# A change to a kernel

A Trainium2 kernel in raw Bass. Each change is traced through the code before it is run; then its result is given, and at the end why.

## The inputs

The reference program's inputs, by name, type and shape:

~~~text
x: float32 [6250, 256]
src: int32 [100000]
dst: int32 [100000]
edge_attr_3: float32 [100000, 3]
edge_type_8: int32 [100000]
L0_gnn_W1: float32 [256, 259]
L0_gnn_b1: float32 [256]
L0_gnn_W2: float32 [256, 512]
L1_gnn_weight: float32 [8, 256, 256]
L1_gnn_bias: float32 [256]
L2_gnn_W: float32 [256, 256]
L2_gnn_att_src: float32 [8, 32]
L2_gnn_att_dst: float32 [8, 32]
L2_gnn_bias: float32 [256]
L2_gnn_gamma: float32 [256]
L2_gnn_beta: float32 [256]
L3_gnn_W: float32 [256, 256]
L3_gnn_b: float32 [256]
~~~

## The kernel

This version passes the check below. Parts that the changes do not touch are left out, as marked.

~~~python
from contextlib import ExitStack
import numpy as np
import concourse.bass as bass
from concourse import mybir
F32 = mybir.dt.float32
BF16 = mybir.dt.bfloat16
I32 = mybir.dt.int32
ALU = mybir.AluOpType
ACT = mybir.ActivationFunctionType
AX = mybir.AxisListType
P = 128
D = 256
HEADS, DH = 8, 32
# ... lines 14 to 17 left out
U = 16
REC = 8
PLACE = 7
AW = D + HEADS
# ... lines 22 to 43 left out
    def count(self, t, back=0):
        c = self.size * t[0] + t[1] + 1 - back
        return None if isinstance(c, int) and c <= 0 else c
# ... lines 47 to 74 left out
def wait_count(eng, sem, count):
    if count is not None and not (isinstance(count, int) and count <= 0):
        eng.wait_ge(sem, count)
class Places:
    def __init__(self, eng, values, ring, back, max_val, least=0):
        self.eng, self.ring, self.back, self.max_val, self.least = eng, ring, back, max_val, least
# ... lines 81 to 116 left out
def constants(nc, c, ctx):
# ... lines 118 to 121 left out
    c.ident = sb("ident", [P, P], F32)
# ... lines 123 to 127 left out
    c.before, c.upto = sb("before", [P, P], F32), sb("upto", [P, P], F32)
# ... lines 129 to 132 left out
    with ExitStack() as st:
        sem = lambda name: nc.alloc_semaphore(name)
# ... lines 135 to 137 left out
        def _(pool):
# ... lines 139 to 143 left out
            nc.gpsimd.memset(c.ident[:, :], 0.0).then_inc(made, 1)
# ... lines 145 to 155 left out
            for m in (c.ident, c.ident_bf):
# ... lines 157 to 180 left out
def list_stage(nc, c, edges, other=None, first=0, end=0):
    sh = c.sh
    NB, ND, COLS, NT = sh.NB, sh.ND, sh.COLS, sh.NT
# ... lines 184 to 188 left out
    with ExitStack() as st:
        sb = lambda name, shape, dt=F32: st.enter_context(nc.sbuf_tensor(f"{name}_{kind}", shape, dt))
        sem = lambda name: nc.alloc_semaphore(f"{name}_{kind}")
# ... lines 192 to 255 left out
        def _(dve):
# ... lines 257 to 288 left out
            else:
                nc.vector.tensor_copy(rec_i[:, :, 2], dst_i[:, :])
                link(nc.vector.tensor_scalar(rec_i[:, :, 0], third[:, :], sh.N, None, ALU.mult))
                link(nc.vector.tensor_tensor(rec_i[:, :, 0], rec_i[:, :, 0], dst_i[:, :], ALU.add))
            dve.wait_ge(counted, NB)
            link(nc.vector.tensor_tensor_scan(incl[0:NB, :], allone[0:NB, :], psT[0:NB, 0:COLS], 0.0, ALU.mult, ALU.add))
            nc.vector.tensor_copy(nb[0:NB, :], incl[0:NB, COLS - 1:COLS]).then_inc(ranked, 1)
            if by_dst:
# ... lines 297 to 301 left out
                nc.vector.scalar_tensor_tensor(over[0:NB, :], nt[0:NB, :], float(-P), nb[0:NB, :],
                                               ALU.mult, ALU.add).then_inc(tiled, 1)
# ... lines 304 to 316 left out
            if by_dst:
# ... lines 318 to 321 left out
                for k, (a, z) in enumerate(halves):
                    nc.vector.tensor_scalar(c.tile_base[:, a:z], ps[1 + k][:, 0:z - a], float(P), None, ALU.mult)
                    nc.vector.tensor_scalar(late[:, ahead + a:ahead + z], ps[1 + k][0:1, 0:z - a], float(XW), None, ALU.mult)
                    nc.vector.tensor_scalar(node[:, ahead_node + a:ahead_node + z], ps[1 + k][32:33, 0:z - a], float(2 * HEADS), None, ALU.mult)
                    link(nc.vector.scalar_tensor_tensor(off_f[:, a:z], tile_no[:, a:z], float(P), ps[3 + k][:, 0:z - a],
                                                        ALU.mult, ALU.add))
# ... lines 328 to 332 left out
        def _(pe):
# ... lines 334 to 344 left out
            if by_dst:
# ... lines 346 to 348 left out
                for k, (a, z) in enumerate(halves):
                    nc.tensor.matmul(ps[1 + k][:, 0:z - a], c.ones[0:NB, :], past[0:NB, a:z], start=True, stop=True).then_inc(summed, 1)
                    nc.tensor.matmul(ps[3 + k][:, 0:z - a], over[0:NB, 0:1].to_broadcast([NB, P]), past[0:NB, a:z],
                                     start=True, stop=True).then_inc(summed, 1)
def place_stage(nc, c, edges):
# ... lines 354 to 356 left out
    with ExitStack() as st:
        sb = lambda name, shape, dt=F32: st.enter_context(nc.sbuf_tensor(f"{name}_{kind}", shape, dt))
        sem = lambda name: nc.alloc_semaphore(f"{name}_{kind}")
# ... lines 360 to 387 left out
        def _(pe):
            for d in range(NB):
                wait_count(pe, raised, d - 3)
                ps = psG[d % 4]
                for a, z in col_halves:
                    nc.tensor.matmul(ps[:, a:z], c.digit_of[0:64 + NB, d:d + 1].to_broadcast([64 + NB, P]),
# ... lines 394 to 434 left out
def edge_pass(nc, c, kind, table, width, index_word, mode):
    sh = c.sh
    NT = sh.NT
    base_f, off_i = c.tile_base, c.tile_off
    rec_d = c.rec_dst
    ring = Ring(NT, U)
    lag = LAG[mode]
    nm = f"{mode}_{index_word}_{kind}"
    cols = {"attend": AW, "max": 0}[mode]
    with ExitStack() as st:
        sb = lambda name, shape, dt: st.enter_context(nc.sbuf_tensor(f"{name}_{nm}", shape, dt))
        pt = lambda name, shape=(P, 512): st.enter_context(nc.psum_tensor(f"{name}_{nm}", list(shape), F32))
        sem = lambda name: nc.alloc_semaphore(f"{name}_{nm}")
        rec = sb("recs", [P, U, REC], F32)
        rec_i = rec[:, :, :].bitcast(I32)
        got = sb("got", [P, U, HEADS if mode == "max" else AW], F32)
        hot = sb("hot", [P, U, P], BF16 if mode == "max" else F32)
        rel = sb("rel", [P, 2, 4], F32)
        rels = sem("rels")
        hot_on_act = mode == "attend"
        gap = sb("gap", [P, 2, 4, P], F32) if hot_on_act else None
        gaps = sem("gaps")
        rec_in = [sem(f"rec_in{s}") for s in range(U)]
        row_in = [sem(f"row_in{s}") for s in range(U)]
        hots, sums, added, start = sem("hots"), sem("sums"), sem("added"), sem("start")
        cleared = sem("cleared")
        if mode == "attend":
            hotT = sb("hotT", [P, 4, P], F32)
            z = sb("z", [P, 2, 2, HEADS], F32)
            msg = sb("msg", [P, 8, AW], F32)
# ... lines 465 to 470 stand in the diff
        if mode == "max":
            out_of = sb("out_of", [P, 4, P], BF16)
            diag = sb("diag", [P, 4, HEADS, P], BF16)
            ident4 = sb("ident4", [P, 4, P], BF16)
            top = sb("top", [P, 4, HEADS], F32)
# ... lines 476 to 483 stand in the diff
            n = fours(t) - back
            return None if isinstance(n, int) and n <= 0 else n
        def pair(t):
            return U // 2 * t[0] + t[1] // 2
        def pairs_done(t, back):
            n = pair(t) + 1 - back
            return None if isinstance(n, int) and n <= 0 else n
        block = st.enter_context(nc.Block())
        @block.sync
        def _(sp):
            if mode == "attend":
                sp.dma_start(beta[:, :], row(c.beta_in, D)).then_inc(beta_in, 16)
            gate = Gate(sp, c.passed["sp"])
            offs = Places(nc.sync, off_i, ring, 0, sh.EP - P)
            def step(i, u):
# ... lines 499 to 511 left out
        def _(pool):
# ... lines 513 to 515 left out
            def step(i, u):
                t = ring.at(i, u)
                free = msgs if mode == "attend" else sums
# ... lines 519 to 528 left out
        def _(dve):
# ... lines 530 to 535 left out
            def add(i, u, back):
# ... lines 537 to 545 left out
                wait_count(dve, added, ring.count(t, 1))
                if mode == "max":
# ... lines 548 to 552 left out
                    nc.vector.tensor_tensor(here, here, top[:, k, :], ALU.max).then_inc(added, 1)
                else:
                    here = c.acc[:, :, :].rearrange("p b w -> p (b w)")[:, bass.ds(place, cols)]
                    nc.vector.tensor_tensor(here, here, psS[t[1] % banks][:, 0:cols], ALU.add).then_inc(added, 1)
# ... lines 557 to 565 left out
                    here, base = base, here
                nc.vector.tensor_tensor(rel[:, u // 4 % 2, :], here, base, ALU.subtract).then_inc(rels, 1)
            def one_hot(i, u):
                t = ring.at(i, u)
                if hot_on_act or t is None or u % 4:
                    return
                dve.wait_ge(rels, fours(t))
                iota = c.iota_bf if mode == "max" else c.iota
                nc.vector.tensor_tensor(hot[:, u:u + 4, :], iota[:, :].unsqueeze(1).to_broadcast([P, 4, P]),
                                        rel[:, u // 4 % 2, :].unsqueeze(2).to_broadcast([P, 4, P]), ALU.is_equal).then_inc(hots, 1)
            if mode == "attend":
                def step(i, u):
                    begin(i, u)
                    scores = ring.at(i, u, 6)
                    if scores is not None and not scores[1] % 2:
                        scores = None
                    if scores is not None:
                        k, q = scores[1] // 2 % 2, 3 * pair(scores)
                        n = psN[k][:, 0:4 * HEADS].rearrange("p (t w) -> p t w", t=2)
                        for s_ in (scores[1] - 1, scores[1]):
                            dve.wait_ge(row_in[s_], 16 * (scores[0] + 1))
                        dve.wait_ge(nodes, ring.count(scores))
                        wait_count(dve, ws, pairs_done(scores, 2))
                        nc.vector.tensor_tensor(z[:, k, :, :], n[:, :, 0:HEADS], got[:, scores[1] - 1:scores[1] + 1, D:AW],
                                                ALU.add).then_inc(zchain, 1)
                    if (t := ring.at(i, u, 10)) is not None:
                        dve.wait_ge(ws, pair(t) + 1)
# ... lines 593 to 599 stand in the diff
                                                       ALU.mult, ALU.max).then_inc(zchain, 1)
                    add(i, u, lag)
                    if scores is not None:
                        dve.wait_ge(zchain, q + 2)
                        nc.vector.scalar_tensor_tensor(z[:, k, :, :], z[:, k, :, :], c.peak[:, 0:1], n[:, :, HEADS:2 * HEADS],
                                                       ALU.subtract, ALU.subtract).then_inc(zchain, 1)
                    one_hot(i, u)
                    if isinstance(i, int) and i == 0 and u < sh.NB // OWN:
                        here = c.acc[:, OWN * u:OWN * (u + 1), 0:D].rearrange("p b (h d) -> p b h d", d=DH)
                        nc.vector.tensor_tensor(here, here, c.own[:, OWN * u:OWN * (u + 1), :].unsqueeze(3).to_broadcast(
                            [P, OWN, HEADS, DH]), ALU.mult).then_inc(cleared, 1)
                    if isinstance(i, int) and (i, u) == (0, sh.NB // OWN):
                        nc.vector.tensor_copy(c.acc[:, 0:sh.NB, D:AW], c.own[:, :, :])
                        nc.vector.memset(c.acc[:, sh.NB, :], 0.0).then_inc(cleared, 1)
                def beside(i, u):
# ... lines 615 to 623 left out
            else:
                def step(i, u):
                    begin(i, u)
                    one_hot(i, u)
                    if (t := ring.at(i, u)) is not None:
# ... lines 629 to 631 left out
                        nc.vector.tensor_scalar(out_of[:, k, :], hot[:, u, :], -1.0, BIG, ALU.add, ALU.mult).then_inc(outs_, 1)
                    if (t := ring.at(i, u, 3)) is not None:
# ... lines 634 to 636 left out
                        for h in range(HEADS // 2):
                            last = nc.vector.tensor_scalar(diag[:, k, h, :], c.ident_bf[:, :], got[:, t[1], h:h + 1], None, ALU.mult)
# ... lines 639 to 645 left out
        def _(act):
            def one_hot(i, u):
                if (t := ring.at(i, u)) is not None and u % 4 == 0:
                    act.wait_ge(rels, fours(t))
                    wait_count(act, hots, fours_before(t, 2))
                    for k in range(4):
                        last = nc.scalar.activation(gap[:, u // 4 % 2, k, :], c.iota[:, :], ACT.Abs, bias=rel[:, u // 4 % 2, k:k + 1])
                    last.then_inc(gaps, 1)
                if (t := ring.at(i, u, 1)) is not None and t[1] % 4 == 0:
                    act.wait_ge(gaps, fours(t))
                    wait_count(act, sums, ring.count((t[0], t[1] + 3), U))
                    nc.scalar.activation(hot[:, t[1]:t[1] + 4, :], gap[:, t[1] // 4 % 2, :, :], ACT.Relu,
                                         bias=c.ones[:, 0:1], scale=-1.0).then_inc(hots, 1)
            if mode == "attend":
                def step(i, u):
                    one_hot(i, u)
                    if (t := ring.at(i, u, 7)) is not None and t[1] % 2:
# ... lines 663 to 668 stand in the diff
                        wait_count(act, nodes, ring.count(t, 4))
                        nc.scalar.copy(hotT[:, t[1] % 4, :], psF[t[1] % 2][:, 0:P]).then_inc(hotTs, 1)
                def beside(i, u):
                    if u == 4:
                        wait_count(act, joined, 2 * i)
                        nc.scalar.activation(h[:, 0, :], c.x[:, bass.ds(i, 1), :].rearrange("p a d -> p (a d)"), ACT.Relu,
                                             bias=c.nbias[:, bass.ds(i, 1)], scale=c.rstd[:, bass.ds(i, 1)]).then_inc(hs, 1)
                ring.run_beside(act, step, beside, sh.NB, 7)
            elif mode == "max":
                def step(i, u):
                    if (t := ring.at(i, u, 3)) is not None:
                        k = t[1] % 4
                        act.wait_ge(row_in[t[1]], 16 * (t[0] + 1))
                        wait_count(act, sums, ring.count(t, 4))
                        for h in range(HEADS // 2, HEADS):
                            last = nc.scalar.activation(diag[:, k, h, :], c.ident_bf[:, :], ACT.Copy, scale=got[:, t[1], h:h + 1])
                        last.then_inc(diag_a, 1)
                ring.run(act, step, lag=3)
        @block.tensor
        def _(pe):
            def gather_sum(i, u, back, rows, ready):
                t = ring.at(i, u, back)
                if t is None:
# ... lines 692 to 698 stand in the diff
                def step(i, u):
                    if u == 0:
                        places.load(i)
                    gather_sum(i, u, 11, lambda t: msg[:, t[1] % 8, :],
                               lambda t: [(msgs, ring.count(t))])
                    if (t := ring.at(i, u, NODE_LAG)) is not None:
                        place = places.of(u)
                        pe.wait_ge(hotTs, ring.count(t))
                        done = pairs_done(t, 2)
                        wait_count(pe, zchain, None if done is None else 3 * done)
                        nc.tensor.matmul(psN[t[1] // 2 % 2][:, 2 * HEADS * (t[1] % 2):2 * HEADS * (t[1] % 2 + 1)],
                                         hotT[:, t[1] % 4, :],
                                         c.node[:, :, :].rearrange("p b w -> p (b w)")[:, bass.ds(place, 2 * HEADS)],
                                         start=True, stop=True).then_inc(nodes, 1)
                    if (t := ring.at(i, u)) is not None:
                        pe.wait_ge(hots, fours(t))
                        wait_count(pe, hotTs, ring.count(t, 2))
                        nc.tensor.transpose(psF[u % 2][:, 0:P], hot[:, u, :], c.ident[:, :]).then_inc(turned, 1)
                ring.run(pe, step, lag=11)
            else:
                def step(i, u):
                    if (t := ring.at(i, u, 4)) is not None:
                        k = t[1] % 4
                        ps = psM[k]
                        pe.wait_ge(outs_, ring.count(t))
                        wait_count(pe, tops, ring.count(t, 4))
                        pe.wait_ge(diag_v, ring.count(t))
                        pe.wait_ge(diag_a, ring.count(t))
                        for half in range(2):
                            o = ps[:, 512 * half:512 * half + 512]
                            nc.tensor.matmul(o, out_of[:, k, :], ident4[:, :, :], start=True, stop=False)
                            last = nc.tensor.matmul(o, hot[:, t[1], :], diag[:, k, 4 * half:4 * half + 4, :], start=False, stop=True)
                        last.then_inc(sums, 1)
                ring.run(pe, step, lag=4)
class PairTables:
    def __init__(self, nc, c, kind, st, shared):
        sb = lambda name, shape, dt=F32: st.enter_context(nc.sbuf_tensor(f"{name}_of_{kind}", shape, dt))
        sem = lambda name: nc.alloc_semaphore(f"{name}_of_{kind}")
# ... lines 737 to 747 left out
    def dve(self, dve):
# ... lines 749 to 751 left out
        base_f, table, done = c.pair_base[self.kind], c.pair_table[self.kind], c.done[self.kind]
# ... lines 753 to 770 left out
        link(nc.vector.scalar_tensor_tensor(self.cut[0:NB, :], nb[0:NB, :], 0.0, self.low[0:NB, :], ALU.is_gt, ALU.mult))
# ... lines 772 to 779 left out
        for k, (a, z) in enumerate(self.halves):
            bucket, cuts, ends = self.ps[k][:, 0:z - a], self.ps[2 + k][:, 0:z - a], self.ps[4 + k][:, 0:z - a]
            nc.vector.tensor_scalar(base_f[:, a:z], bucket, float(P), None, ALU.mult)
            nc.vector.tensor_scalar(table[0:1, ahead + a:ahead + z], bucket[0:1, :], float(XW), None, ALU.mult)
            nc.vector.scalar_tensor_tensor(done[:, a:z], ends[0:1, :], 1.0, self.tile_no[0:1, a:z], ALU.add, ALU.add)
            link(nc.vector.tensor_tensor(self.at[:, a:z], self.tile_no[:, a:z], cuts, ALU.subtract))
        nc.vector.tensor_scalar(self.at_i[64:65, :], self.at[64:65, :], most, None, ALU.min)
        nc.vector.tensor_scalar(table[32:33, EARLY:EARLY + NT], self.at[32:33, :], most, float(P), ALU.min, ALU.mult)
# ... lines 788 to 790 left out
        nc.vector.tensor_scalar(table[64:65, ahead_got:ahead_got + NT], self.at_i[64:65, :], float(AW), None,
                                ALU.mult).then_inc(self.told, 1)
    def tensor(self, pe, free):
# ... lines 794 to 801 left out
        for k, (a, z) in enumerate(self.halves):
            nc.tensor.matmul(self.ps[k][:, 0:z - a], c.ones[0:NB, :], self.past[0:NB, a:z], start=True, stop=True)
            nc.tensor.matmul(self.ps[2 + k][:, 0:z - a], self.cut[0:NB, 0:1].to_broadcast([NB, P]), self.past[0:NB, a:z],
                             start=True, stop=True)
            nc.tensor.matmul(self.ps[4 + k][:, 0:z - a], self.cut[0:NB, 0:1].to_broadcast([NB, P]), self.over[0:NB, a:z],
# ... lines 807 to 830 left out
def pair_pass(nc, c, kind, table, width, index_word, mode):
# ... lines 832 to 834 left out
    base_f, words, done = c.pair_base[kind], c.pair_table[kind], c.done[kind]
# ... lines 836 to 840 left out
    with ExitStack() as st:
        sb = lambda name, shape, dt: st.enter_context(nc.sbuf_tensor(f"{name}_{nm}", shape, dt))
        pt = lambda name, shape=(P, 512): st.enter_context(nc.psum_tensor(f"{name}_{nm}", list(shape), F32))
        sem = lambda name: nc.alloc_semaphore(f"{name}_{nm}")
        tile_rec = sb("tile_rec", [P, U, REC], F32)
        rec = sb("recs", [P, U, REC], F32)
        got = sb("got", [P, U, AW], F32)
        hot = sb("hot", [P, U, P], F32)
# ... lines 849 to 852 left out
        landed, rels, hots, sums, added, start, cleared = [
            sem(x) for x in ("landed", "rels", "hots", "sums", "added", "start", "cleared")]
        if mlp:
# ... lines 856 to 860 left out
            msg = sb("msg", [P, 8, D], F32)
            pre = sb("pre", [P, 4, D], F32)
            w1b = sb("w1b", [3, D], F32)
            turned, feats, edged, pres, msgs, w_in = [sem(x) for x in ("turned", "feats", "edged", "pres", "msgs", "w_in")]
            spreads, w_split, w_laid, padded = sem("spreads"), sem("w_split"), sem("w_laid"), sem("padded")
            psF = st.enter_context(nc.psum_tensor(f"psF_{nm}", [P, 1024], BF16))
            psE = [pt(f"psE{k}") for k in range(4)]
        used = pres if mlp else sums
        banks = 3 if mlp else 4
        psS = [pt(f"psS{k}") for k in range(banks)]
        def bank_back(t):
            if banks == 4:
                return 4
            return {0: 1, 1: 4, 2: 4}.get(t[1], 3)
# ... lines 875 to 881 left out
        def _(sp):
# ... lines 883 to 892 left out
            pairs_of = Places(nc.sync, (done, 0), tiles, U, sh.NT, least=1)
# ... lines 894 to 925 left out
        def _(dve):
# ... lines 927 to 938 left out
            if mlp:
                slots = Places(nc.vector, (words[64:65, :], got_lag), pairs, got_lag, (U - 1) * AW)
                needs = Places(nc.vector, (words[96:97, :], got_lag // share), shared, got_lag // share, sh.COLS, least=1)
            def add(i, u):
# ... lines 943 to 950 left out
                wait_count(dve, added, pairs.count(t, 1))
                here = c.acc[:, :, :].rearrange("p b w -> p (b w)")[:, bass.ds(places.of(u), cols)]
                nc.vector.tensor_tensor(here, here, psS[t[1] % banks][:, 0:cols], ALU.add).then_inc(added, 1)
# ... lines 954 to 961 left out
            def one_hot(i, u):
# ... lines 963 to 966 left out
                for k in range(4):
                    last = nc.vector.tensor_scalar(hot[:, u + k, :], c.iota[:, :], rel[:, u // 4 % 2, k:k + 1], None, ALU.is_equal)
                last.then_inc(hots, 1)
            def step(i, u):
                begin(i, u)
                if mlp:
# ... lines 973 to 975 left out
                    if (t := pairs.at(i, u, got_lag)) is not None:
# ... lines 977 to 979 left out
                        wait_count(dve, msgs, pairs.count(t, 4))
# ... lines 981 to 987 left out
        def _(act):
# ... lines 989 to 1004 left out
            def step(i, u):
# ... lines 1006 to 1008 left out
                if (t := pairs.at(i, u)) is not None and t[1] % 4 == 0:
                    for s_ in range(t[1], t[1] + 4):
                        act.wait_ge(rec_in[s_], 16 * (t[0] + 1))
                    wait_count(act, turned, fours_before(t, 2))
                    parts = rec[:, t[1]:t[1] + 4, :].bitcast(BF16)[:, :, 4:13]
                    nc.scalar.copy(spread[:, t[1] // 4 % 2, :, 0:27].rearrange("p s (j r) -> p s j r", r=9),
                                   parts.unsqueeze(2).to_broadcast([P, 4, 3, 9])).then_inc(spreads, 1)
                if (t := pairs.at(i, u, 1)) is not None and t[1] % 4 == 0:
                    act.wait_ge(turned, fours(t))
                    wait_count(act, edged, fours_before(t, 2))
                    nc.scalar.copy(feat[:, t[1] // 4 % 2, :], psF[:, 0:P]).then_inc(feats, 1)
                if (t := pairs.at(i, u, 5)) is not None:
                    act.wait_ge(pres, pairs.count(t))
                    wait_count(act, sums, pairs.count(t, 8))
                    nc.scalar.activation(msg[:, t[1] % 8, :], pre[:, t[1] % 4, :], ACT.Relu).then_inc(msgs, 1)
            pairs.run(act, step, lag=5 if mlp else 0)
        @block.tensor
        def _(pe):
            if mlp:
                pe.wait_ge(w_laid, 36 * 16)
            else:
                slots = Places(nc.tensor, (words[64:65, :], got_lag), pairs, got_lag, (U - 1) * AW)
                needs = Places(nc.tensor, (words[96:97, :], got_lag // share), shared, got_lag // share, sh.COLS, least=1)
                flat = got[:, :, :].rearrange("p s w -> p (s w)")
            def step(i, u):
                if not mlp:
# ... lines 1035 to 1037 left out
                    if (t := pairs.at(i, u)) is not None:
# ... lines 1039 to 1041 left out
                        wait_count(pe, added, pairs.count(t, bank_back(t)))
                        nc.tensor.matmul(psS[t[1] % banks][:, 0:cols], hot[:, t[1], :], flat[:, bass.ds(slots.of(u), cols)],
                                         start=True, stop=True).then_inc(sums, 1)
                    return
                if (t := pairs.at(i, u)) is not None and u % 4 == 0:
                    pe.wait_ge(spreads, fours(t))
                    wait_count(pe, feats, fours_before(t, 1))
                    nc.tensor.transpose(psF[:, 0:P], spread[:, u // 4 % 2, :, :].rearrange("p s r -> p (s r)"),
                                        c.ident_bf[:, :]).then_inc(turned, 1)
# ... lines 1051 to 1057 left out
                if (t := pairs.at(i, u, 8)) is not None:
                    pe.wait_ge(msgs, pairs.count(t))
                    pe.wait_ge(hots, fours(t))
                    wait_count(pe, added, pairs.count(t, bank_back(t)))
                    nc.tensor.matmul(psS[t[1] % banks][:, 0:cols], hot[:, t[1], :], msg[:, t[1] % 8, :],
# ... lines 1063 to 1079 left out
def norm_ends(nc, c, dve, roots):
# ... lines 1081 to 1085 left out
    nc.vector.scalar_tensor_tensor(c.nbias[:, :], c.stat[:, :, 0], -1.0, c.rstd[:, :], ALU.mult, ALU.mult)
# ... lines 1087 to 1090 left out
def row(ap, n):
    return ap.rearrange("(a n) -> a n", a=1).to_broadcast([P, n])
def stats_stage(nc, c, edges, first, end):
    sh = c.sh
    ring = Ring(sh.NB, 7)
    nm = "stats"
    with ExitStack() as st:
        sb = lambda name, shape, dt=F32: st.enter_context(nc.sbuf_tensor(f"{name}_{nm}", shape, dt))
        stats, moments = sb("stats", [P, 7, 6]), sb("moments", [P, 7, 2])
        stated = nc.alloc_semaphore(f"stated_{nm}")
# ... lines 1101 to 1116 left out
def table_stage(nc, c, layer, edges, first, end):
    sh = c.sh
    G = 7
    ring = Ring(sh.NB, G)
# ... lines 1121 to 1124 left out
    with ExitStack() as st:
        sb = lambda name, shape, dt=F32: st.enter_context(nc.sbuf_tensor(f"{name}_{nm}", shape, dt))
        pt = lambda name: st.enter_context(nc.psum_tensor(f"{name}_{nm}", [P, 512], F32))
        sem = lambda name: nc.alloc_semaphore(f"{name}_{nm}")
# ... lines 1129 to 1134 left out
        psT = [pt("psT0"), pt("psT1")]
        psO = [pt(f"psO{k}") for k in range(4)]
        w_in, hs, turned, hTs, made, outs = [sem(x) for x in ("w_in", "hs", "turned", "hTs", "made", "outs")]
# ... lines 1138 to 1177 left out
        def _(act):
            def step(i, u):
                if (t := ring.at(i, u)) is not None:
                    T = ring.count(t) - 1
                    wait_count(act, turned, ring.count(t, G))
                    nc.scalar.activation(h[:, u, :], c.x[:, bass.ds(T, 1), :].rearrange("p a d -> p (a d)"), ACT.Relu,
                                         bias=c.nbias[:, bass.ds(T, 1)], scale=c.rstd[:, bass.ds(T, 1)]).then_inc(hs, 1)
                if (t := ring.at(i, u, 2)) is not None:
                    act.wait_ge(turned, ring.count(t))
                    wait_count(act, made, ring.count(t, G - 2))
                    nc.scalar.copy(hT[:, t[1], :], psT[t[1] % 2][:, 0:D]).then_inc(hTs, 1)
# ... lines 1189 to 1207 left out
        def _(pe):
            pe.wait_ge(w_in, 16 * {0: 2, 1: NREL}[layer])
            def step(i, u):
                if (t := ring.at(i, u)) is not None:
                    pe.wait_ge(hs, ring.count(t))
                    wait_count(pe, hTs, ring.count(t, 1 if u == 0 else 2))
                    for k in range(2):
                        last = nc.tensor.transpose(psT[u % 2][:, k * P:(k + 1) * P], h[:, u, k * P:(k + 1) * P], c.ident[:, :])
                    last.then_inc(turned, 1)
# ... lines 1217 to 1228 left out
def sage_update(nc, c, edges, first, end):
    sh = c.sh
    G = 7
    ring = Ring(sh.NB, G)
    with ExitStack() as st:
        sb = lambda name, shape, dt=F32: st.enter_context(nc.sbuf_tensor(f"{name}_sage", shape, dt))
        pt = lambda name: st.enter_context(nc.psum_tensor(f"{name}_sage", [P, 512], F32))
        sem = lambda name: nc.alloc_semaphore(f"{name}_sage")
# ... lines 1237 to 1242 left out
        psT = [pt("psT0"), pt("psT1")]
        psO = [pt("psO0"), pt("psO1")]
        w_in, hns, turned, turned_back, made, rs, sqs, step_, stated = [sem(x) for x in (
            "w_in", "hns", "turned", "turned_back", "made", "rs", "sqs", "step_", "stated")]
# ... lines 1247 to 1258 left out
        def _(act):
            def step(i, u):
                if (t := ring.at(i, u)) is not None:
                    T = ring.count(t) - 1
                    wait_count(act, turned, ring.count(t, G))
                    nc.scalar.activation(hn[:, u, 0:D], c.x[:, bass.ds(T, 1), :].rearrange("p a d -> p (a d)"), ACT.Relu,
                                         bias=c.nbias[:, bass.ds(T, 1)], scale=c.rstd[:, bass.ds(T, 1)])
                    nc.scalar.copy(hn[:, u, D:2 * D], c.acc[:, bass.ds(T, 1), 0:D].rearrange("p a d -> p (a d)")).then_inc(hns, 1)
# ... lines 1267 to 1280 left out
        def _(pe):
            pe.wait_ge(w_in, 16)
            def step(i, u):
                if (t := ring.at(i, u)) is not None:
                    pe.wait_ge(hns, ring.count(t))
                    wait_count(pe, turned_back, ring.count(t, 1 if u == 0 else 2))
                    for k in range(4):
                        last = nc.tensor.transpose(psT[u % 2][:, k * P:(k + 1) * P], hn[:, u, k * P:(k + 1) * P], c.ident[:, :])
                    last.then_inc(turned, 1)
# ... lines 1290 to 1298 left out
        def _(dve):
            def round_end(i):
# ... lines 1301 to 1305 left out
                for s in range(G):
                    here = c.x[:, bass.ds(G * i + s, 1), :].rearrange("p a d -> p (a d)")
                    last = nc.vector.scalar_tensor_tensor(here, r[:, s, :], nrm[:, s:s + 1], here, ALU.mult, ALU.add)
# ... lines 1309 to 1313 left out
            def a_round(i):
                for s in range(G):
                    t = (i, s)
                    dve.wait_ge(turned, ring.count(t))
# ... lines 1318 to 1321 left out
def rgcn_update(nc, c):
    sh = c.sh
    G = 7
    ring = Ring(sh.NB, G)
    R = ring.rounds
    with ExitStack() as st:
        sb = lambda name, shape, dt=F32: st.enter_context(nc.sbuf_tensor(f"{name}_rgcn", shape, dt))
        pt = lambda name: st.enter_context(nc.psum_tensor(f"{name}_rgcn", [P, 512], F32))
        sem = lambda name: nc.alloc_semaphore(f"{name}_rgcn")
# ... lines 1331 to 1337 left out
        psT = [pt("psT0"), pt("psT1")]
        psO = [pt(f"psO{k}") for k in range(4)]
        b_in, degs, deg_root, sums, xs, stated = [sem(x) for x in ("b_in", "degs", "deg_root", "sums", "xs", "stated")]
        w_in, w_made, begun, rooted, scaled, normed = [sem(x) for x in ("w_in", "w_made", "begun", "rooted", "scaled", "normed")]
        hs, turned, hTs, made, outs, noted = [sem(x) for x in ("hs", "turned", "hTs", "made", "outs", "noted")]
# ... lines 1343 to 1345 left out
        def _(sp):
# ... lines 1347 to 1350 left out
            def send(i, u):
# ... lines 1352 to 1355 left out
                sp.dma_start(c.gtab[bass.ds(P * T, rows), :], flat(c.acc[0:rows, bass.ds(T, 1), 0:AW])).then_inc(left, 16)
                sp.dma_start(c.stab[bass.ds(P * T, rows), :], flat(c.acc[0:rows, bass.ds(T, 1), D:AW])).then_inc(left, 16)
# ... lines 1358 to 1362 left out
        def _(act):
# ... lines 1364 to 1368 left out
            def rows(i):
                act.wait_ge(normed, i + 1)
                for s in range(G + 4):
                    if s < G:
                        T = G * i + s
                        if s == 0:
                            wait_count(act, turned, G * i)
                        nc.scalar.activation(h[:, s, :], flat(c.x[:, bass.ds(T, 1), :]), ACT.Relu,
                                             bias=c.nbias[:, bass.ds(T, 1)], scale=c.rstd[:, bass.ds(T, 1)]).then_inc(hs, 1)
                    if 2 <= s < G + 2:
                        act.wait_ge(turned, G * i + s - 1)
                        if s == 2:
                            wait_count(act, made, G * i)
                        nc.scalar.copy(hT[:, s - 2, :], psT[s % 2][:, 0:D]).then_inc(hTs, 1)
                    if s >= 4:
                        act.wait_ge(made, G * i + s - 3)
                        nc.scalar.copy(flat(c.acc[:, bass.ds(G * i + s - 4, 1), :]), psO[s % 4][:, 0:XW]).then_inc(outs, 1)
# ... lines 1386 to 1391 left out
        def _(dve):
# ... lines 1393 to 1396 left out
            def update(i):
                here = c.acc[:, G * i:G * (i + 1), 0:D]
                nc.vector.tensor_tensor(here, here, bias[:, :].unsqueeze(1).to_broadcast([P, G, D]), ALU.add).then_inc(sums, 1)
# ... lines 1400 to 1413 left out
            def norms(i):
# ... lines 1415 to 1417 left out
                nc.vector.scalar_tensor_tensor(c.nbias[:, G * i:G * (i + 1)], moments[:, i % 2, :, 0], -1.0,
                                               c.rstd[:, G * i:G * (i + 1)], ALU.mult, ALU.mult).then_inc(normed, 1)
# ... lines 1420 to 1423 left out
            for a in range(2):
                for k in range(2):
                    nc.vector.tensor_tensor(prod[:, k, :], w[:, k, 0:D], att[:, a, :], ALU.mult).then_inc(w_made, 1)
                    n += 1
                    dve.wait_ge(w_made, n)
                    nc.vector.tensor_reduce(w[:, k, D + HEADS * a:D + HEADS * (a + 1)],
                                            prod[:, k, :].rearrange("p (h d) -> p h d", d=DH), AX.X, ALU.add).then_inc(w_made, 1)
# ... lines 1431 to 1440 left out
            nc.vector.tensor_tensor(c.dinv[:, :], deg[:, :], pos[:, :], ALU.mult)
# ... lines 1442 to 1444 left out
        def _(pe):
            pe.wait_ge(w_made, 8)
            def a_round(i):
                for s in range(G + 1):
                    if s < G:
                        pe.wait_ge(hs, G * i + s + 1)
                        wait_count(pe, hTs, G * i + s - 1 if s else G * i)
                        for k in range(2):
                            last = nc.tensor.transpose(psT[s % 2][:, k * P:(k + 1) * P], h[:, s, k * P:(k + 1) * P], c.ident[:, :])
                        last.then_inc(turned, 1)
# ... lines 1455 to 1463 left out
def range_stage(nc, c):
    sh = c.sh
    with ExitStack() as st:
        sb = lambda name, shape, dt=F32: st.enter_context(nc.sbuf_tensor(f"{name}_range", shape, dt))
        sem = lambda name: nc.alloc_semaphore(f"{name}_range")
# ... lines 1469 to 1479 left out
        def _(dve):
# ... lines 1481 to 1483 left out
            nc.vector.tensor_scalar(most[:, HEADS:2 * HEADS], most[:, HEADS:2 * HEADS], -1.0, None, ALU.mult).then_inc(tops, 1)
# ... lines 1485 to 1487 left out
            nc.vector.tensor_copy(c.top[:, :, 0:HEADS], every[:, 0:HEADS].unsqueeze(1).to_broadcast([P, sh.NB + 1, HEADS]))
# ... lines 1489 to 1492 left out
def attention_guard(nc, c):
    sh = c.sh
    with ExitStack() as st:
# ... lines 1496 to 1498 left out
        chain, zs, mosts, alls = [nc.alloc_semaphore(f"{x}_guard") for x in ("chain", "zs", "mosts", "alls")]
# ... lines 1500 to 1507 left out
        def _(dve):
# ... lines 1509 to 1516 left out
            link(nc.vector.scalar_tensor_tensor(m[:, :, :], m[:, :, :], SLOPE, m[:, :, :], ALU.mult, ALU.max))
            nc.vector.tensor_reduce(most[:, :], m[:, :, :].rearrange("p b h -> p (b h)"), AX.X, ALU.max).then_inc(mosts, 1)
            link(nc.vector.tensor_tensor(z[:, :, :], a_src, a_dst, ALU.add))
            link(nc.vector.scalar_tensor_tensor(z[:, :, :], z[:, :, :], SLOPE, z[:, :, :], ALU.mult, ALU.max))
            nc.vector.tensor_tensor(z[:, :, :], z[:, :, :], m[:, :, :], ALU.subtract).then_inc(zs, 1)
            link(nc.vector.scalar_tensor_tensor(low[:, :], c.peak[:, :], SLOPE, c.peak[:, :], ALU.mult, ALU.max))
# ... lines 1523 to 1528 left out
        def _(act):
            act.wait_ge(zs, 1)
            nc.scalar.activation(c.own[:, :, :], z[:, :, :], ACT.Exp)
def attention_update(nc, c):
# ... lines 1533 to 1537 left out
    with ExitStack() as st:
        sb = lambda name, shape, dt=F32: st.enter_context(nc.sbuf_tensor(f"{name}_gat", shape, dt))
        pt = lambda name: st.enter_context(nc.psum_tensor(f"{name}_gat", [P, 512], F32))
        sem = lambda name: nc.alloc_semaphore(f"{name}_gat")
# ... lines 1542 to 1548 left out
        psM, psV = pt("psM"), pt("psV")
        par_in, rden_s, rowed, folded, added = [sem(x) for x in ("par_in", "rden_s", "rowed", "folded", "added")]
# ... lines 1551 to 1556 left out
        by_head = lambda ap: ap.rearrange("p b (h d) -> p b h d", d=DH)
        over_rows = lambda ap: ap.unsqueeze(1).to_broadcast([P, G, D])
# ... lines 1559 to 1570 left out
        def _(dve):
            nc.vector.reciprocal(rden[:, :, :], c.acc[:, 0:sh.NB, D:AW]).then_inc(rden_s, 1)
# ... lines 1573 to 1576 left out
            for g in range(R + 1):
                if g < R:
                    nc.vector.tensor_tensor(by_head(group(g)), by_head(group(g)),
                                            rden[:, G * g:G * (g + 1), :].unsqueeze(3).to_broadcast([P, G, HEADS, DH]),
                                            ALU.mult).then_inc(rowed, 1)
# ... lines 1582 to 1585 left out
            nc.vector.scalar_tensor_tensor(mean[:, :], psM[:, 0:D], 1.0 / N, bias[:, :], ALU.mult, ALU.add).then_inc(meant, 1)
# ... lines 1587 to 1595 left out
            nc.vector.tensor_scalar(scale[:, :], psV[:, 0:D], 1.0 / N, EPS, ALU.mult, ALU.add).then_inc(var_in, 1)
# ... lines 1597 to 1599 left out
            nc.vector.tensor_tensor(scale[:, :], scale[:, :], gamma[:, :], ALU.mult).then_inc(scale_s, 1)
            dve.wait_ge(scale_s, 2)
            dve.wait_ge(centred, R)
            def update(g):
                nc.vector.tensor_tensor(prod[:, g % 2, :, :], group(g), over_rows(scale[:, :]), ALU.mult).then_inc(prods, 1)
# ... lines 1605 to 1619 left out
            def norms(g):
# ... lines 1621 to 1624 left out
                nc.vector.tensor_tensor(here, here, c.dinv[:, G * g:G * (g + 1)], ALU.mult).then_inc(shifted, 1)
                dve.wait_ge(shifted, 3 * g + 2)
                nc.vector.scalar_tensor_tensor(shift[:, g % 2, :], moments[:, g % 2, :, 0], -1.0, here, ALU.mult, ALU.mult).then_inc(shifted, 1)
# ... lines 1628 to 1635 left out
        def _(act):
            for g in range(R):
                act.wait_ge(centred, g + 1)
                wait_count(act, folded, R + g - 1)
                wait_count(act, added, R * (G - HERE + 1) + (g - 1) * (G - HERE + 1) if g >= 2 else 0)
# ... lines 1641 to 1653 left out
        def _(pe):
            def over_nodes(ps, source, ready, phase, done):
                for g in range(R):
                    pe.wait_ge(ready, g + 1)
                    for s in range(HERE, G):
                        rows = sh.LAST if G * g + s == sh.NB - 1 else P
                        nc.tensor.matmul(ps[:, 0:D], c.ones[0:rows, :], source(g)[0:rows, s, :], start=(g == 0 and s == HERE),
                                         stop=False, skip_group_check=True).then_inc(added, 1)
                    pe.wait_ge(folded, R * phase + g + 1)
                    last = nc.tensor.matmul(ps[:, 0:D], c.ones[:, :], some[:, g, :], start=False, stop=(g == R - 1), skip_group_check=True)
                    if g < R - 1:
                        last.then_inc(added, 1)
                last.then_inc(done, 1)
            over_nodes(psM, group, rowed, 0, summed)
            over_nodes(psV, lambda g: sq[:, g % 2, :, :], squared, 1, varied)
def gcn_output(nc, c):
    sh = c.sh
    G = 7
    ring = Ring(sh.NB, G)
    with ExitStack() as st:
        sb = lambda name, shape, dt=F32: st.enter_context(nc.sbuf_tensor(f"{name}_gcn", shape, dt))
        pt = lambda name: st.enter_context(nc.psum_tensor(f"{name}_gcn", [P, 512], F32))
        sem = lambda name: nc.alloc_semaphore(f"{name}_gcn")
# ... lines 1677 to 1679 left out
        psT = [pt("psT0"), pt("psT1")]
        psO = [pt("psO0"), pt("psO1")]
        w_in, scaled, turned, aTs, made, ys, zs, outs = [sem(x) for x in (
            "w_in", "scaled", "turned", "aTs", "made", "ys", "zs", "outs")]
# ... lines 1684 to 1701 left out
        def _(act):
            def step(i, u):
                if (t := ring.at(i, u)) is not None:
                    T = ring.count(t) - 1
                    wait_count(act, turned, ring.count(t, G))
                    nc.scalar.activation(a[:, u, :], flat(c.acc[:, bass.ds(T, 1), 0:D]), ACT.Copy,
                                         scale=c.dinv[:, bass.ds(T, 1)]).then_inc(scaled, 1)
                if (t := ring.at(i, u, 2)) is not None:
                    act.wait_ge(turned, ring.count(t))
                    wait_count(act, made, ring.count(t, G - 2))
                    nc.scalar.copy(aT[:, t[1], :], psT[t[1] % 2][:, 0:D]).then_inc(aTs, 1)
            ring.run(act, step, lag=2)
        @block.tensor
        def _(pe):
            pe.wait_ge(w_in, 32)
            def step(i, u):
                if (t := ring.at(i, u)) is not None:
                    pe.wait_ge(scaled, ring.count(t))
                    wait_count(pe, aTs, ring.count(t, 1 if u == 0 else 2))
                    for k in range(2):
                        last = nc.tensor.transpose(psT[u % 2][:, k * P:(k + 1) * P], a[:, u, k * P:(k + 1) * P], c.ident[:, :])
                    last.then_inc(turned, 1)
# ... lines 1724 to 1732 left out
        def _(dve):
            dve.wait_ge(w_in, 32)
            def step(i, u):
# ... lines 1736 to 1739 left out
                if (t := ring.at(i, u, 2)) is not None:
# ... lines 1741 to 1743 left out
                    nc.vector.scalar_tensor_tensor(z[:, t[1], :], y[:, t[1], :], SLOPE, y[:, t[1], :], ALU.mult, ALU.max).then_inc(zs, 1)
# ... lines 1745 to 1755 left out
def gnn_stack(nc, x_in, src_in, dst_in, attr_in, type_in, w1t_in, b1_in, w2t_in, wrel_in, bias1_in, watt_in,
# ... lines 1757 to 1767 left out
    c.gtab, c.stab, c.htab = dram("gtab", [sh.N, AW]), dram("stab", [sh.N, HEADS]), dram("htab", [sh.N, D])
    with ExitStack() as ctx:
# ... lines 1770 to 1773 left out
        tile_table, done = sb("tile_table", [P, sh.NT + U], I32), sb("done", [P, sh.NT], I32)
        c.done = {"dst": done[0:1, :], "src": done[32:33, :]}
# ... lines 1776 to 1814 left out
        stage(nc, edge_pass, c, "dst", c.gtab, AW, 0, "attend")
# ... lines 1816 to 1836 left out
~~~

## The check

Each version is built for the chip and then run in the instruction-level simulator with its race detector on. The run must end, and the outputs must be finite and agree with the reference within bounds. A version can fail by a data race, a semaphore race, a deadlock, NaN or inf, wrong values, a read of memory that it has not written, or a refusal by the build. The simulator fills memory that was never written with NaN and refuses most reads of bytes that still belong to an earlier tile.

## Change 1, to the kernel above

~~~diff
--- before.py
+++ after.py
@@ -465,6 +465,8 @@
             turned, hotTs, nodes, ws, msgs, zchain = [sem(x) for x in ("turned", "hotTs", "nodes", "ws", "msgs", "zchain")]
             psF = [pt("psF0"), pt("psF1")]
             psN = [pt("psN0"), pt("psN1")]
+            psW = pt("psW")
+            weight = psW[:, 0:8 * HEADS].rearrange("p (t w) -> p t w", t=8)
             h = sb("h", [P, 1, D], F32)
             beta = sb("beta", [P, D], F32)
             hs, joined, beta_in = sem("hs"), sem("joined"), sem("beta_in")
@@ -476,8 +478,10 @@
             diag_a, diag_v, outs_, tops = [sem(x) for x in ("diag_a", "diag_v", "outs", "tops")]
             psM = [pt(f"psM{k}", (P, 1024)) for k in range(4)]
         else:
-            banks = 4
+            banks = 3
             psS = [pt(f"psS{k}") for k in range(banks)]
+        def bank_back(t):
+            return {0: 1, 1: 4, 2: 4}.get(t[1], 3)
         def fours(t):
             return U // 4 * t[0] + t[1] // 4 + 1
         def fours_before(t, back):
@@ -593,7 +597,7 @@
                         nc.vector.tensor_tensor(
                             msg[:, t[1] % 8, 0:D].rearrange("p (h d) -> p h d", d=DH),
                             got[:, t[1], 0:D].rearrange("p (h d) -> p h d", d=DH),
-                            msg[:, t[1] % 8, D:AW].unsqueeze(2).to_broadcast([P, HEADS, DH]), ALU.mult).then_inc(msgs, 1)
+                            weight[:, t[1] % 8, :].unsqueeze(2).to_broadcast([P, HEADS, DH]), ALU.mult).then_inc(msgs, 1)
                     if scores is not None:
                         dve.wait_ge(zchain, q + 1)
                         nc.vector.scalar_tensor_tensor(z[:, k, :, :], z[:, k, :, :], SLOPE, z[:, k, :, :],
@@ -663,6 +667,7 @@
                         act.wait_ge(zchain, 3 * pair(t) + 3)
                         wait_count(act, sums, ring.count(t, 8))
                         m = t[1] % 8
+                        nc.scalar.activation(weight[:, m - 1:m + 1, :], z[:, t[1] // 2 % 2, :, :], ACT.Exp)
                         nc.scalar.activation(msg[:, m - 1:m + 1, D:AW], z[:, t[1] // 2 % 2, :, :], ACT.Exp).then_inc(ws, 1)
                     if (t := ring.at(i, u, 2)) is not None:
                         act.wait_ge(turned, ring.count(t))
@@ -692,7 +697,7 @@
                     return
                 for s_, n_ in ready(t):
                     pe.wait_ge(s_, n_)
-                wait_count(pe, added, ring.count(t, banks))
+                wait_count(pe, added, ring.count(t, bank_back(t)))
                 nc.tensor.matmul(psS[t[1] % banks][:, 0:cols], hot[:, t[1], :], rows(t), start=True, stop=True).then_inc(sums, 1)
             if mode == "attend":
                 places = Places(nc.tensor, c.node_i, ring, NODE_LAG, sh.NB * 2 * HEADS)
~~~

### Trace

1. The diff, hunk by hunk.
 - It adds `psW` (one bank) and the view `weight`, 8 slots of 8 fp32 (256 bytes of the bank).
 - `banks` goes 4 to 3, so psS loses a bank; `bank_back` is new.
 - DVE's msg multiply reads `weight[:, t[1] % 8, :]` instead of `msg[..., D:AW]`.
 - ACT gains an Exp of z into `weight[:, m - 1:m + 1, :]`, before the Exp carrying `ws`.
 - PE's gather waits `added` with `bank_back(t)`.

2. PSUM space. Attend held psF 2 + psN 2 + psS 4 = 8 banks; now it is 2 + 2 + 1 + 3 = 8. Max mode has psM, four times 4 KiB = 8 banks, and does not reach the changed `else`. It fits.

3. Does `bank_back` match `t[1] % 3` with U = 16? Slot 0 of round 1 uses bank 0, last used by slot 15 (15 % 3 = 0): back 1. Slot 1 uses bank 1, last used by 13: back 4. Slot 2 uses bank 2, last by 14: back 4. Slot 3 uses bank 0, last by slot 0: back 3. Slot 15 follows 12: back 3. At (1,0) the wait is added >= 17 - 1 = 16, which is exactly tile 15's add. In round 0, (0,0) gives 0 and (0,1), (0,2) give negatives, so no wait. DVE's add reads `psS[t[1] % banks]` with the same modulus. Correct.

4. Can back 1 deadlock? PE's gather of tile T, slot 0, at PE step T+11 needs add of T-1, done by DVE at step T-1+lag. In that step DVE first may need nodes of tile T-7+lag, which PE has issued only up to T+10-NODE_LAG. The cycle is absent if lag + NODE_LAG <= 17. `LAG` and `NODE_LAG` stand in lines left out. Not decidable here; gather at 11 puts lag at 11 or more, so a small NODE_LAG leaves room.

5. Operand legality. ACT writes fp32 to PSUM; the Trainium skill's PSUM page allows ScalarE 4-byte writes. DVE's multiply has one SBUF input (`got`) and one PSUM input (`weight`), and at most one PSUM tensor input is the limit. Broadcast on the last dim is a free-dim step 0. Legal.

6. Is `weight` written before it is read? Pair 0: ACT writes slots 0:2, then the second Exp increments `ws`. DVE at lag 10 waits `ws >= pair(t) + 1` = 1. ScalarE's queue is strict FIFO and the increment rides the later instruction, so the earlier Exp is covered. The denominators in `msg[..., D:AW]` are still written for PE. No unwritten read.

7. Is a slot overwritten early? For t = (0,9), m = 1, ACT waits `sums >= 10 - 8` = 2, so tiles 0 and 1 were summed, which needed their `msgs`, hence DVE's reads of slots 0 and 1. z reuse waits `ws`, on the second Exp, after both reads. Byte-wise WAR closes.

8. All eight slots share one bank and all 128 partitions. Can ACT write one slot while DVE reads another? ACT for pair p waits `zchain >= 3p + 3` and the sums eight back. Take scores tile 9, p = 4, DVE step 15: DVE reads weight for tile 5, then the last z operation makes zchain 15. ACT waits 3*4+3 = 15 and sums >= 2, then writes slots 0:2 of psW (tiles 8, 9).

9. Meanwhile DVE step 16 reads tile 6 (pair 3): `ws >= 4`, already met by pair 3. It reads slot 6 of psW. Step 17 reads tile 7, slot 7, likewise with ws >= 4. Only tile 8 in step 18 needs ws >= 5. Does anything put these two reads before or after ACT's write for pair 4? zchain 15 precedes both; `ws` 5 is not asked until step 18; sums >= 2 concerns tiles 0 and 1. Nothing orders them.

10. The same pattern recurs for each pair: write of p against reads of both tiles of p - 1. The PSUM page says any pairing of ScalarE and VectorE on one bank and quadrant collides, even at disjoint columns, and that the hardware does not arbitrate. The other banks in this pass are handed over whole: psN by zchain counts over pairs, psF by hotTs, psS by added.

11. Weighing. Bytes, counts, banks and psS rotation hold; the deadlock question rests on unseen lags. The unordered ACT write and DVE read in the psW bank follow from printed lines and occur from the second pair onward. The forecast is a PSUM bank conflict; the remaining doubt is whether the check judges by bank or by bytes, and the hidden lags.

Verdict before the run: it fails with a data race (chance of passing: 27 in 100).

### Result

The version failed with a data race.

~~~text
PsumBankConflict: PSUM bank conflict (core 0): DVE READ(psW_attend_0_dst) and the earlier Activation WRITE(psW_attend_0_dst) both use PSUM bank 4, partitions 0-31, and nothing orders them: the earlier instruction is Activation instruction #3508 and engine DVE is only synchronized with Activation instructions through #3504.
Prior Instruction I-21675 : ACT Activation wait:S[zchain_attend_0_dst]>=6 out=[dt.float32@psW_attend_0_dst_set+16:[[512, 128], [1, 16]]] in=[dt.float32@z_attend_0_dst_set+16:[[32, 128], [1, 16]], 0, 1, 0] func=ActivationFunctionType.Exp 
Current Instruction I-20236 : DVE TensorTensor wait:S[ws_attend_0_dst]>=1 out=[dt.float32@msg_attend_0_dst_set:[[2112, 128], [1, 256]]] in=[dt.float32@got_attend_0_dst_set:[[4224, 128], [1, 256]], dt.float32@psW_attend_0_dst_set:[[512, 128], [1, 8], [0, 32]]] op=AluOpType.mult  update:S[msgs_attend_0_dst]++1
~~~

## Trying a fix

Steps 9 and 10 found it. The Activation write waiting zchain >= 6 at psW+16 is pair 1; the DVE read waiting ws >= 1 is tile 0 of pair 0, same bank. Alternate pairs need separate banks; psS must yield one.

~~~diff
--- before.py
+++ after.py
@@ -466,6 +466,6 @@
             psF = [pt("psF0"), pt("psF1")]
             psN = [pt("psN0"), pt("psN1")]
-            psW = pt("psW")
-            weight = psW[:, 0:8 * HEADS].rearrange("p (t w) -> p t w", t=8)
+            psW = [pt("psW0"), pt("psW1")]
+            weight = [w_[:, 0:2 * HEADS].rearrange("p (t w) -> p t w", t=2) for w_ in psW]
             h = sb("h", [P, 1, D], F32)
             beta = sb("beta", [P, D], F32)
@@ -479,8 +479,6 @@
             psM = [pt(f"psM{k}", (P, 1024)) for k in range(4)]
         else:
-            banks = 3
+            banks = 2
             psS = [pt(f"psS{k}") for k in range(banks)]
-        def bank_back(t):
-            return {0: 1, 1: 4, 2: 4}.get(t[1], 3)
         def fours(t):
             return U // 4 * t[0] + t[1] // 4 + 1
@@ -598,5 +596,5 @@
                             msg[:, t[1] % 8, 0:D].rearrange("p (h d) -> p h d", d=DH),
                             got[:, t[1], 0:D].rearrange("p (h d) -> p h d", d=DH),
-                            weight[:, t[1] % 8, :].unsqueeze(2).to_broadcast([P, HEADS, DH]), ALU.mult).then_inc(msgs, 1)
+                            weight[t[1] // 2 % 2][:, t[1] % 2, :].unsqueeze(2).to_broadcast([P, HEADS, DH]), ALU.mult).then_inc(msgs, 1)
                     if scores is not None:
                         dve.wait_ge(zchain, q + 1)
@@ -668,5 +666,5 @@
                         wait_count(act, sums, ring.count(t, 8))
                         m = t[1] % 8
-                        nc.scalar.activation(weight[:, m - 1:m + 1, :], z[:, t[1] // 2 % 2, :, :], ACT.Exp)
+                        nc.scalar.activation(weight[t[1] // 2 % 2][:, :, :], z[:, t[1] // 2 % 2, :, :], ACT.Exp)
                         nc.scalar.activation(msg[:, m - 1:m + 1, D:AW], z[:, t[1] // 2 % 2, :, :], ACT.Exp).then_inc(ws, 1)
                     if (t := ring.at(i, u, 2)) is not None:
@@ -698,5 +696,5 @@
                 for s_, n_ in ready(t):
                     pe.wait_ge(s_, n_)
-                wait_count(pe, added, ring.count(t, bank_back(t)))
+                wait_count(pe, added, ring.count(t, banks))
                 nc.tensor.matmul(psS[t[1] % banks][:, 0:cols], hot[:, t[1], :], rows(t), start=True, stop=True).then_inc(sums, 1)
             if mode == "attend":
~~~

For pair p, zchain 3p + 3 comes in DVE step 2p + 7, after the read of tile 2p - 3, the last of pair p - 2, so two banks suffice. PSUM stays at 2 + 2 + 2 + 2 = 8 banks. With U = 16 even, two psS banks need back 2 at every slot. The new risk is a deadlock through the unseen LAG and NODE_LAG, but back 2 asks for less than the back 1 it replaces at slot 0. Chance of passing: 86 in 100.

The patched version passed the check.

The run confirms that with two `psW` banks the waits on `zchain` and `ws` order ACT and DVE in each bank, and that back 2 on two `psS` banks neither races nor deadlocks in the check; the patched version was not run on a chip. It cures the fault and keeps the weights in PSUM, but gives up the third `psS` bank and `bank_back`. "Alternate pairs need separate banks; psS must yield one" is too strong: a wait for `msgs` >= 2p before ACT's write for pair p would order one bank. That version was not run, and whether it deadlocks rests on `LAG` and `NODE_LAG`, left out. Outside slot 0, back 2 asks more than back 3 or 4.

## Why change 1 failed

The rule, from the message and the PSUM page, counts bank and quadrant, not bytes. Before the change DVE read the weights from `msg[..., D:AW]`, which is in SBUF, so byte order through `ws` and `sums` was enough and no PSUM bank passed between ACT and DVE.

The fault can also show on a chip: the PSUM page measured ScalarE against VectorE on one bank and quadrant, disjoint columns included, raising an error and returning wrong data when they overlap. This kernel on a chip: not run.

The trace in hindsight. The forecast was right. Steps 8 to 10 decided it. Step 4 says "gather at 11 puts lag at 11 or more"; that does not follow, because DVE and PE steps are not in lockstep and the multiply at 10 stands before `add(i, u, lag)`, so the printed order permits 10. Its deadlock doubt rested on `LAG` and `NODE_LAG`, left out. The patched version drops `bank_back` in `edge_pass` for back 2 on two banks, so its pass does not test the three-bank rotation or its back 1 in the attend pass; step 3's count for them holds on the printed lines, and the deadlock question for them there stays open. The result settles that for ACT against DVE in PSUM the check judges by bank and quadrant, not by bytes.

To carry over. When a value exchanged between ScalarE and VectorE moves into slots of one PSUM bank, check that every access by one of the two engines, read or write, is ordered with every access by the other in that bank and quadrant, whichever slots the two touch.
